# Two self-attention layers, two batch-normalised convolutions and a covariance-based normalisation

A Trainium2 kernel in raw Bass, and a series of changes to it. Each change is traced through the code, then its result is given.

The kernel holds eight 64-channel images of 16 by 16 as four pairs on 128 partitions and runs `ITERS` = 8 attention steps, one per layer and pair. TensorE issues projections, scores, transposed scores and mixes; VectorE takes maxima and moves results out of PSUM; ScalarE runs the exponentials and logarithms; GpSimd splits operands and computes the softmax shifts. After the attention come two convolutions with batch statistics and a small elimination on a covariance matrix. The eight PSUM banks are shared by hand under names such as `pb_rep`, `pb_v`, `pb_s`, `pb_t` and `pb_conv`. Each engine runs its own stream, and only semaphore counts order one engine against another.

## The inputs

The reference program's inputs, by name, type and shape:

~~~text
x: float32 [8, 64, 16, 16]
L0_conv_Wq: float32 [8, 64]
L0_conv_bq: float32 [8]
L0_conv_Wk: float32 [8, 64]
L0_conv_bk: float32 [8]
L0_conv_Wv: float32 [32, 64]
L0_conv_bv: float32 [32]
L0_conv_Wo: float32 [64, 32]
L0_conv_bo: float32 [64]
L0_conv_gamma: float32 [1]
L1_conv_Wq: float32 [8, 64]
L1_conv_bq: float32 [8]
L1_conv_Wk: float32 [8, 64]
L1_conv_bk: float32 [8]
L1_conv_Wv: float32 [64, 64]
L1_conv_bv: float32 [64]
L2_conv_gamma0: float32 [64]
L2_conv_beta0: float32 [64]
L2_conv_w0: float32 [64, 64, 3, 3]
L2_conv_gamma1: float32 [64]
L2_conv_beta1: float32 [64]
L2_conv_w1: float32 [64, 64, 3, 3]
L3_conv_weight: float32 [4, 4, 16]
L3_conv_bias: float32 [4, 16]
~~~

## The kernel

This version passes the check below. Parts that the changes do not touch are left out, as marked.

~~~python
from contextlib import ExitStack
import concourse.bass as bass
import numpy as np
from concourse import mybir
F32 = mybir.dt.float32
F16 = mybir.dt.float16
BF16 = mybir.dt.bfloat16
U32 = mybir.dt.uint32
ALU = mybir.AluOpType
ACT = mybir.ActivationFunctionType
AX = mybir.AxisListType
P = 128
B, C, H, W = 8, 64, 16, 16
G = 2
PAIRS = B // G
N = H * W
CH = N // P
FREE = PAIRS * N
LAYERS = 2
ITERS = LAYERS * PAIRS
CQ = C // 8
CV = C // 2
PARTS = ((0, 0), (0, 1), (1, 0), (1, 1), (0, 2), (2, 0), (1, 2), (2, 1))
SPLIT = 3
BLOCK = 32
PART_ROWS = (0, 64, 96)
TAPS = 9
WP = W + 2
HALF = 512
Q = 4
CJ = C // Q
NTOT = B * N
BN_EPS = 1e-5
M2 = 2
WARM = (4, 13, 2, 9, 3, 15)
WARM_START = (6, 1, 2)
WARM_ATTENTION = (1, 1, 4, 2)
E_SQUARE_MIN = 1e-37
FP16_ROOM = 128.0
(P_BQK0, P_BQK1, P_GAMMA, P_BO, P_BV0, P_BV1, P_BNG0, P_BNB0, P_BNG1, P_BNB1,
 P_BIAS3) = range(11)
P_W3 = 11
P_COLS = P_W3 + Q * Q
K_ID = 0
K_MH = K_ID + P
K_FIRST = K_MH + 1
K_AVG = K_FIRST
K_DIF = K_AVG + P
K_REP = K_DIF + P
K_ONES = K_REP + P
K_MASKJ = K_ONES + P
K_HOT = K_MASKJ + C
K_EXPO = K_HOT + Q
K_EPSN = K_EXPO + Q
K_OWN = K_EPSN + Q * Q
K_COLS = K_OWN + G * P
A_P0, A_V0, A_O0, A_P1, A_V1 = (P * n for n in range(5))
A_COLS = 5 * P
# ... lines 59 to 78 left out
def selectors():
    out = np.zeros((P, 3, P), np.float16)
    out[:, 0] = np.eye(P)
    for g in range(G):
        for n, pair in enumerate(PARTS):
            for o in range(2):
                for ch in range(CQ):
                    row = PART_ROWS[pair[o]] + (o * G + g) * CQ + ch
                    out[row, 1 + o, g * C + n * CQ + ch] = 1.0
    return out
def build(nc, x, attn_w, params, consts, select, conv_w, out):
    with ExitStack() as ctx:
        def sb(name, shape, dt=F32):
            return ctx.enter_context(nc.sbuf_tensor(name, shape, dt))
        def sem(name):
            return ctx.enter_context(nc.semaphore(name))
# ... lines 95 to 156 left out
        res = sb("res", [P, PAIRS, N])
        banks = [ctx.enter_context(nc.psum_tensor(f"bank{n}", [P, HALF], F32)) for n in range(8)]
        pb_rep, pb_v, pb_pv = banks[0], banks[1], banks[3]
        pb_rows = pb_v[:, N:2 * N]
        pb_s, pb_t = [banks[n] for n in (2, 4, 5)], banks[6:8]
        pb_conv = [[banks[n] for n in ns] for ns in ((0, 1, 4, 5), (6, 7, 2, 0))]
        pb_small = banks[3]
        pb_e = banks[5]
        pb_yt = banks[4:6]
        pb_gram = banks[1]
        pb_out = pb_conv[1]
        pb_warm = banks[6]
        pb_q = banks[0]
        pb_mean = banks[7]
        R_COL = 64
        pb_taps = banks[2][:, N:N + C]
        pb_pivot = banks[1][:, N:N + 1]
        pb_bias = banks[4]
        pb_means = banks[2]
        x_in = [sem(f"x_in{n}") for n in range(PAIRS)]
        p0_in, vo0_in, aw1_in = sem("p0_in"), sem("vo0_in"), sem("aw1_in")
        prm_in, id_in, half_in, kst_in = sem("prm_in"), sem("id_in"), sem("half_in"), sem("kst_in")
        cw_in = [sem(f"cw_in{n}") for n in range(2)]
        pads_set = sem("pads_set")
        wv0_mm, wv0_set, const0_set = sem("wv0_mm"), sem("wv0_set"), sem("const0_set")
        gbo_set = sem("gbo_set")
# ... lines 183 to 219 left out
        dmean_out = sem("dmean_out")
        hot = kst[:, K_HOT:K_HOT + Q]
        block = ctx.enter_context(nc.Block())
        def x_of(i):
            lay, b = divmod(i, PAIRS)
            return xs[lay][:, b * N:(b + 1) * N]
        def wait_x(eng, i):
            if i < PAIRS:
                eng.wait_ge(x_in[i], 16)
            else:
                eng.wait_ge(x_out, i - PAIRS + 1)
        def mixed(i):
            return pb_pv[:, 0:N] if i < ITERS - 1 else pb_v[:, 0:N]
        def lanes(g):
            return slice(g * C, (g + 1) * C)
        def quarter(q):
            return slice(q * N, (q + 1) * N)
        def proj(i):
            return (banks[7] if i in (1, 3) else pb_pv)[:, N:2 * N]
        def bias_of(i):
            return P_BQK0 if i < PAIRS else P_BQK1
        def tops(t):
            return t.bitcast(BF16)[:, 1::2]
        def shifts_of(i, part):
            return shift[:, i % 2].rearrange("p u (g c) -> p g u c", g=G)[:, :, :, part]
        def shift_tops(i, part):
            view = shift[:, i % 2].bitcast(BF16)
            return view.rearrange("p u (g c) -> p g u c", g=G)[:, :, :, 2 * part + 1]
        def padded(t, rows, q):
            return t[rows, q, 1:H + 1, 1:W + 1]
        def img(ap):
            return ap.rearrange("p (r w) -> p r w", r=H)
        @block.sync
        def _(sp):
            sp.dma_start(xs[0][:, quarter(0)], x[:, quarter(0)]).then_inc(x_in[0], 16)
            sp.dma_start(prm[:], params).then_inc(prm_in, 16)
            sp.dma_start(xs[0][:, quarter(1)], x[:, quarter(1)]).then_inc(x_in[1], 16)
            sp.dma_start(half[:], select).then_inc(half_in, 16)
            for b in range(2, PAIRS):
                sp.dma_start(xs[0][:, quarter(b)], x[:, quarter(b)]).then_inc(x_in[b], 16)
            sp.dma_start(aw[:, A_P1:], attn_w[:, A_P1:]).then_inc(aw1_in, 16)
            sp.dma_start(kst[:, 0:K_FIRST], consts[:, 0:K_FIRST]).then_inc(id_in, 16)
            for n in range(2):
                sp.dma_start(cw[n][:], conv_w[n].rearrange("p (t c) -> p t c", t=TAPS)).then_inc(cw_in[n], 16)
            sp.dma_start(kst[:, K_FIRST:], consts[:, K_FIRST:]).then_inc(kst_in, 16)
            for k in range(2):
                sp.wait_ge(res_act, k + 1)
# ... lines 267 to 271 left out
        def _(pool):
            zeroed = [t[:].rearrange("p b r w -> p (b r w)").bitcast(U32) for t in conv_in[0] + conv_in[1]]
            nc.gpsimd.memset(shift[:], 0.0).then_inc(shift_set, 1)
            nc.gpsimd.memset(ones16[:], 1.0).then_inc(ones16_set, 1)
            nc.gpsimd.memset(zeroed[0], 0).then_inc(pads_set, 1)
            def later_parts(i):
                pool.wait_ge(part0_out, i + 1)
                pool.wait_ge(part2_out, i)
                some = cut[PART_ROWS[1]:P, i]
                nc.gpsimd.tensor_tensor(some, some, tops(some), ALU.subtract).then_inc(part1_out, 1)
                pool.wait_ge(part1_out, i + 1)
                some = cut[PART_ROWS[2]:P, i]
                nc.gpsimd.tensor_tensor(some, some, tops(some), ALU.subtract).then_inc(part2_out, 1)
            def shifts(i):
                pool.wait_ge(ln_out, i + 1)
                pool.wait_ge(part2_out, 2 if i == 0 else min(max(i + 2, PAIRS), ITERS))
                if i == 0:
                    pool.wait_ge(shift_set, 1)
                if i >= 2:
                    pool.wait_ge(rows_mm, i - 1)
                nc.gpsimd.tensor_tensor(shifts_of(i, 0), negmax[:, i % 2].rearrange("p (g u) -> p g u", g=G),
                                        lntot[:, i % 2].rearrange("p (g u) -> p g u", g=G),
                                        ALU.subtract).then_inc(shift0_out, 1)
                pool.wait_ge(shift0_out, i + 1)
                nc.gpsimd.tensor_tensor(shifts_of(i, 1), shifts_of(i, 0), shift_tops(i, 0),
                                        ALU.subtract).then_inc(shift1_out, 1)
                pool.wait_ge(shift1_out, i + 1)
                nc.gpsimd.tensor_tensor(shifts_of(i, 2), shifts_of(i, 1), shift_tops(i, 1),
                                        ALU.subtract).then_inc(shift_out, 1)
            pool.wait_ge(pads_set, 1)
            later_parts(1)
            shifts(0)
            pool.wait_ge(shift_out, 1)
            later_parts(2)
            later_parts(3)
            for i in range(ITERS - 1):
                shifts(i + 1)
                pool.wait_ge(shift_out, i + 2)
                if PAIRS <= i + 3 < ITERS:
                    later_parts(i + 3)
                if 1 <= i < len(zeroed):
                    pool.wait_ge(part2_out, min(max(i + 4, PAIRS), ITERS))
                    nc.gpsimd.memset(zeroed[i], 0).then_inc(pads_set, 1)
                    pool.wait_ge(pads_set, i + 1)
            pool.wait_ge(prm_in, 16)
            pool.wait_ge(x_out, PAIRS)
            nc.gpsimd.tensor_scalar(base[:], x_of(ITERS - 1), prm[:, P_BV1:P_BV1 + 1], 1.0,
                                    ALU.add, ALU.mult).then_inc(base_out, 1)
            pool.wait_ge(base_out, 1)
            pool.wait_ge(id_in, 16)
            mh = kst[:, K_MH:K_MH + 1]
            for n in range(2):
                pool.wait_ge(sign_out, n + 1)
                pool.wait_ge(pow2_out, n + 1)
                nc.gpsimd.tensor_scalar(taps[n][:], sign[n][:], bn_t[n][:, 2:3], 1.0,
                                        ALU.mult, ALU.mult).then_inc(taps_out, 1)
            for n in range(2):
                pool.wait_ge(var_out, n + 1)
                if n == 1:
                    pool.wait_ge(lo1_out, PAIRS - 1)
                nc.gpsimd.tensor_tensor(rstd[n][:], mv[n][:, 1:2], mh, ALU.pow).then_inc(rstd_out, 1)
                pool.wait_ge(rstd_out, n + 1)
                pool.wait_ge(z0_out, n + 1)
                nc.gpsimd.tensor_tensor(bn_s[n][:], bn_t[n][:, 4:5], rstd[n][:], ALU.mult).then_inc(scale_out, 1)
                pool.wait_ge(scale_out, n + 1)
                nc.gpsimd.tensor_tensor(bn_b[n][:], mv[n][:, 0:1], bn_s[n][:], ALU.mult).then_inc(shift_part, 1)
                pool.wait_ge(shift_part, n + 1)
                nc.gpsimd.tensor_tensor(bn_b[n][:], bn_t[n][:, 5:6], bn_b[n][:], ALU.subtract).then_inc(shift0_set, 1)
                pool.wait_ge(shift0_set, n + 1)
                for q in range(1, PAIRS):
# ... lines 342 to 351 left out
            pool.wait_ge(pivot_out, 1)
            nc.gpsimd.tensor_tensor(root[:], pivot[:, 0:2], kst[:, K_EXPO:K_EXPO + 2], ALU.pow).then_inc(root_out, 1)
            pool.wait_ge(root_out, 1)
            pool.wait_ge(pivot_out, 2)
            nc.gpsimd.tensor_tensor(root2[:], pivot[:, 2:3], expo[2], ALU.pow).then_inc(root2_out, 1)
            pool.wait_ge(root2_out, 1)
            pool.wait_ge(pivot_out, 3)
            nc.gpsimd.tensor_tensor(piv[:], pivot[:, 3:4], expo[3], ALU.pow).then_inc(piv_out, 1)
        @block.scalar
        def _(act):
            act.dma_start(aw[:, A_P0:A_V0], attn_w[:, A_P0:A_V0]).then_inc(p0_in, 16)
            act.dma_start(aw[:, A_V0:A_P1], attn_w[:, A_V0:A_P1]).then_inc(vo0_in, 16)
            nc.scalar.preload_act_table_set("natural_log_exp_and_others")
            act.wait_ge(prm_in, 16)
            def value_weights():
                nc.scalar.activation(gbo[:], prm[:, P_BO:P_BO + 1], ACT.Identity,
                                     scale=prm[:, P_GAMMA:P_GAMMA + 1]).then_inc(gbo_set, 1)
                act.wait_ge(wv0_mm, 1)
                nc.scalar.activation(wv0[:], pb_e[:, 0:P], ACT.Identity,
                                     scale=prm[:, P_GAMMA:P_GAMMA + 1]).then_inc(wv0_set, 1)
                act.wait_ge(gbo_set, 1)
                nc.scalar.activation(const0[:], pb_e[:, P:P + 1], ACT.Identity, scale=prm[:, P_GAMMA:P_GAMMA + 1],
                                     bias=gbo[:]).then_inc(const0_set, 1)
            def totals(i, g):
# ... lines 376 to 378 left out
                for t in range(CH):
                    n = g * CH + t
                    part = pb_s[(2 * i + g) % 3][:, t * N:(t + 1) * N]
                    nc.scalar.activation(part, part, ACT.Exp,
                                         bias=negmax[:, i % 2, n:n + 1],
                                         accum_out=total[:, i % 2, n:n + 1]).then_inc(total_out, 1)
                if g == 1:
                    act.wait_ge(total_out, 4 * i + 4)
                    nc.scalar.activation(lntot[:, i % 2, :], total[:, i % 2, :], ACT.Ln).then_inc(ln_out, 1)
            def exps(i):
                if i >= 2:
                    act.wait_ge(pv_mm, i - 1)
                for g in range(G):
                    act.wait_ge(t_mm, 2 * i + g + 1)
                    nc.scalar.activation(probs[:, i % 2, g], pb_t[g][:].rearrange("p (t n) -> p t n", t=CH),
                                         ACT.Exp).then_inc(exp_out, 1)
            def shift_rows(i):
                act.wait_ge(rows_mm, i + 1)
                if i >= 2:
                    act.wait_ge(t_mm, 2 * (i - 1))
                nc.scalar.activation(shift_t[:, i % 2, :], pb_rows, ACT.Identity).then_inc(rows_out, 1)
            value_weights()
            totals(0, 0)
# ... lines 402 to 481 left out
        def _(pe):
            mm = nc.tensor.matmul
            ident = kst[:, K_ID:K_ID + P]
            def value_weights():
                pe.wait_ge(vo0_in, 16)
                pe.wait_ge(prm_in, 16)
                mm(pb_e[:, 0:P], aw[0:C, A_V0:A_V0 + P], aw[0:C, A_O0:A_O0 + P], start=True, stop=True)
                mm(pb_e[:, P:P + 1], aw[0:C, A_O0:A_O0 + P], prm[0:C, P_BV0:P_BV0 + 1],
                   start=True, stop=True).then_inc(wv0_mm, 1)
            one = nc.const_aps.tensor(1.0, (P, 1), BF16)
            filler, filled = one.to_broadcast([P, P]), one.to_broadcast([P, HALF])
            def keep_warm(count, bank=pb_warm):
                for _ in range(count):
                    mm(bank[:], filler, filled, start=True, stop=True)
            def project(i):
                wait_x(pe, i)
                if i in (0, PAIRS):
                    pe.wait_ge(p0_in if i == 0 else aw1_in, 16)
                if i >= 2:
                    pe.wait_ge(part0_out, i - 1 if i < PAIRS else i)
                w = A_P0 if i < PAIRS else A_P1
                mm(proj(i), aw[:, w:w + P], x_of(i), start=True, stop=True).then_inc(proj_mm, 1)
            def replicate(i):
                pe.wait_ge(part2_out, i + 1)
                if i == 0:
                    pe.wait_ge(half_in, 16)
                else:
                    pe.wait_ge(qk_out, i)
                for o in range(2):
                    last = mm(pb_rep[:, o * N:(o + 1) * N], half[:, 1 + o, :], tops(cut[:, i]), start=True, stop=True)
                last.then_inc(rep_mm, 1)
            def values(i):
                if i >= PAIRS:
                    wait_x(pe, i)
                if i >= 1:
                    pe.wait_ge(v_out, i)
                    pe.wait_ge(rows_out, i)
                if i == 0:
                    pe.wait_ge(wv0_set, 1)
                wv = wv0[:] if i < PAIRS else aw[:, A_V1:A_V1 + P]
                for t in range(CH):
                    last = mm(pb_v[:, t * P:(t + 1) * P], x_of(i)[:, t * P:(t + 1) * P], wv,
                              start=True, stop=True)
                last.then_inc(v_mm, 1)
            def scores(i):
                pe.wait_ge(qk_out, i + 1)
                for g in range(G):
                    unit = 2 * i + g
                    if unit >= 3:
                        pe.wait_ge(total_out, CH * (unit - 2))
                    if unit == 2:
                        pe.wait_ge(const0_set, 1)
                for t in range(CH):
                    for g in range(G):
                        rows = slice(C * g, C * (g + 1))
                        last = mm(pb_s[(2 * i + g) % 3][:, t * N:(t + 1) * N], qk[rows, i, 0, t * P:(t + 1) * P],
                                  qk[rows, i, 1, :], start=True, stop=True)
                        if t == CH - 1:
                            last.then_inc(s_mm, 1)
            def scores_t(i):
                if i == 0:
# ... lines 543 to 546 left out
                for t in range(CH):
                    for g in range(G):
                        rows = slice(C * g, C * (g + 1))
                        mm(pb_t[g][:, t * N:(t + 1) * N], qk[rows, i, 1, t * P:(t + 1) * P],
                           qk[rows, i, 0, :], start=(t == 0), stop=False, skip_group_check=True)
                pe.wait_ge(rows_out, i + 1)
                for g in range(G):
                    rows = slice(C * g, C * (g + 1))
                    mm(pb_t[g][:].rearrange("p (t n) -> p t n", t=CH), ones16[rows, :],
                       shift_t[rows, i % 2, :].unsqueeze(1).to_broadcast([C, CH, N]),
                       start=False, stop=True, skip_group_check=True).then_inc(t_mm, 1)
            def shifts_to_rows(i):
                pe.wait_ge(shift_out, i + 1)
                pe.wait_ge(v_out, i + 1)
                tops = shift[:, i % 2].bitcast(BF16)
                for u in range(CH):
                    last = mm(pb_rows[:, u * P:(u + 1) * P], tops[:, u, 1::2], half[:, 0, :], start=True, stop=True)
                last.then_inc(rows_mm, 1)
            def mix(i):
                pe.wait_ge(v_out, i + 1)
                if i < ITERS - 1:
                    pe.wait_ge(part0_out, min(max(i + 4, PAIRS), ITERS))
                    if i >= 1:
                        pe.wait_ge(x_out, i)
                else:
                    pe.wait_ge(rows_out, ITERS)
                    pe.wait_ge(base_out, 1)
                    pe.wait_ge(id_in, 16)
                    mm(mixed(i), ident, base[:], start=True, stop=False, skip_group_check=True)
                for g in range(G):
                    pe.wait_ge(exp_out, 2 * i + g + 1)
                    for t in range(CH):
                        last = mm(mixed(i)[g * C:(g + 1) * C], vt[:, i % 2, t, g * C:(g + 1) * C],
                                  probs[:, i % 2, g, t, :], start=(t == 0 and i < ITERS - 1), stop=(t == CH - 1),
                                  skip_group_check=(i == ITERS - 1))
                last.then_inc(pv_mm, 1)
            keep_warm(WARM_START[0], pb_t[0])
            project(0)
            project(1)
            keep_warm(WARM_START[1], pb_t[0])
            replicate(0)
            value_weights()
            scores(0)
            project(2)
            replicate(1)
            values(0)
            scores(1)
            project(3)
            keep_warm(WARM_START[2], pb_t[0])
            shifts_to_rows(0)
            scores_t(0)
            values(1)
            replicate(2)
            for i in range(ITERS):
                if PAIRS <= i + 3 < ITERS:
                    project(i + 3)
                if i + 2 < ITERS:
                    scores(i + 2)
                else:
                    keep_warm(WARM_ATTENTION[i + 2 - ITERS], pb_rep)
                if i + 1 < ITERS:
                    shifts_to_rows(i + 1)
                if i == ITERS - 2:
                    scores_t(ITERS - 1)
                mix(i)
                if i + 2 < ITERS:
                    values(i + 2)
                if i + 3 < ITERS:
                    replicate(i + 3)
                if i + 1 < ITERS - 1:
                    scores_t(i + 1)
            def combine(n, some):
                for g in range(G):
                    last = mm(pb_small[:, (PAIRS * g + some.start) * 6:(PAIRS * g + some.stop) * 6],
                              kst[:, K_OWN + g * P:K_OWN + (g + 1) * P],
                              stats[n][:, some.start * 6:some.stop * 6], start=True, stop=True)
                if some.stop == PAIRS:
                    last.then_inc(comb_mm, 1)
            def conv_taps(n, q, some):
                for k in some:
                    dy, dx = divmod(k, 3)
                    for g in range(G):
                        last = mm(img(pb_conv[n][q][lanes(g), 0:N]), taps[n][:, k, :],
                                  conv_in[n][g][:, q, dy:dy + H, dx:dx + W],
                                  start=(k == 0), stop=(k == TAPS - 1))
                if k == TAPS - 1:
                    last.then_inc(conv_mm, 1)
            def inputs_ready(n, q):
                pe.wait_ge(lo0_out, n * PAIRS + q + 1)
                if q == 0:
                    pe.wait_ge(lo1_first, n + 1)
                else:
                    pe.wait_ge(lo1_out, n * (PAIRS - 1) + q)
            def conv(n, q):
                inputs_ready(n, q)
                conv_taps(n, q, range(TAPS))
            def transposed(q):
                pe.wait_ge(yc_out, q + 1)
                if q >= 2:
                    pe.wait_ge(yt_out, q - 1)
                for k in range(2):
                    col = (2 * q + k) * P
                    last = nc.tensor.transpose(pb_yt[q % 2][:, k * P:(k + 1) * P], yc[:, col:col + P], ident)
                last.then_inc(yt_mm, 1)
            def gram(q):
                pe.wait_ge(yt_out, q + 1)
                for k in range(2 * q, 2 * q + 2):
                    for g in range(G):
                        last = mm(pb_gram[lanes(g), 0:C], yt[:, k, g, 0:C], yt[:, k, g, :],
                                  start=(k == 0), stop=(k == FREE // P - 1), skip_group_check=True)
                if q == PAIRS - 1:
                    last.then_inc(gram_mm, 1)
            pe.wait_ge(kst_in, 16)
            pe.wait_ge(wabs_out, 2)
            for n in range(2):
                last = mm(pb_mean[:, n:n + 1], kst[:, K_ONES:K_ONES + P], wabs[n][:],
                          start=True, stop=True)
            last.then_inc(e_mm, 1)
            pe.wait_ge(x_out, ITERS - 1)
            pe.wait_ge(stats0_out, PAIRS - 1)
            combine(0, range(PAIRS - 1))
            pe.wait_ge(last_stats, 1)
            combine(0, range(PAIRS - 1, PAIRS))
            keep_warm(WARM[1], pb_q)
            pe.wait_ge(taps_out, 1)
            pe.wait_ge(x_last, 1)
            for q in range(PAIRS):
                conv(0, q)
            pe.wait_ge(eps1_set, 1)
            pe.wait_ge(stats_out, PAIRS - 1)
            combine(1, range(PAIRS - 1))
            pe.wait_ge(stats_out, PAIRS)
            combine(1, range(PAIRS - 1, PAIRS))
            pe.wait_ge(taps_out, 2)
            for k in range(TAPS):
                last = mm(pb_taps, half[:, 0, :], taps[1][:, k, :], start=(k == 0), stop=(k == TAPS - 1))
            last.then_inc(tap_mm, 1)
            keep_warm(WARM[3])
            pe.wait_ge(z0_out, 2)
            mm(pb_small[:, R_COL:R_COL + Q * Q], kst[:, K_REP:K_REP + P], kst[:, K_EPSN:K_EPSN + Q * Q],
               start=True, stop=False, skip_group_check=True)
            conv(1, 0)
            pe.wait_ge(tap_sum_out, 1)
            pe.wait_ge(act_out, PAIRS)
            pe.wait_ge(hi0_out, PAIRS + 2)
            mm(pb_pivot, tap_all[:].rearrange("p g c -> p (g c)"), act_sum[:],
               start=True, stop=True).then_inc(pivot_mm, 1)
            conv(1, 1)
            conv(1, 2)
            inputs_ready(1, PAIRS - 1)
            conv_taps(1, PAIRS - 1, range(0, 5))
            transposed(0)
            transposed(1)
            conv_taps(1, PAIRS - 1, range(5, TAPS))
            gram(0)
            transposed(2)
            gram(1)
# ... lines 704 to 707 left out
            pe.wait_ge(sum_out, 1)
            mm(pb_means[:, 0:Q], kst[:, K_REP:K_REP + P], sum_q[:], start=True, stop=True).then_inc(means_mm, 1)
            mm(pb_bias[:, 0:1], kst[:, K_AVG:K_AVG + P], sum_all[:], start=True, stop=True).then_inc(sum_mm, 1)
            pe.wait_ge(cov_out, 1)
            mm(pb_small[:, R_COL:R_COL + Q * Q], kst[:, K_REP:K_REP + P],
               cov_q[:].rearrange("p i r -> p (i r)"), start=False, stop=True,
               skip_group_check=True).then_inc(cov_mm, 1)
            keep_warm(WARM[5])
            pe.wait_ge(fw_out, 1)
            weights = final_w[:].rearrange("p q j -> p (q j)")
            for k in range(0, PAIRS, 2):
                pe.wait_ge(zc_out, k + 2)
                for g in range(G):
                    for half_out in range(2):
                        last = mm(pb_out[k + g][lanes(half_out), 0:N], weights[lanes(g)],
                                  zc[lanes(g), quarter(k + half_out)], start=True, stop=True)
                    last.then_inc(fin_mm, 1)
        @block.vector
        def _(dve):
            ve = nc.vector
            steps = [0]
            def step(ins):
                ins.then_inc(dve_step, 1)
                steps[0] += 1
                dve.wait_ge(dve_step, steps[0])
            dve.wait_ge(prm_in, 16)
            def power_of_two(n):
                t, col = bn_t[n], (P_BNG0, P_BNG1)[n]
                step(ve.tensor_reduce(t[:, 0:1], prm[:, col:col + 2], AX.X, ALU.max, apply_absolute_value=True))
                step(ve.tensor_scalar(t[:, 1:2], t[:, 0:1], 1e-30, 1.0 / FP16_ROOM, ALU.max, ALU.mult))
                step(ve.tensor_scalar(t[:, 2:3].bitcast(U32), t[:, 1:2].bitcast(U32), 0x7F800000, None,
                                      ALU.bitwise_and))
                ve.reciprocal(t[:, 3:4], t[:, 2:3]).then_inc(pow2_out, 1)
                dve.wait_ge(pow2_out, n + 1)
                step(ve.tensor_scalar(t[:, 4:6], prm[:, col:col + 2], t[:, 3:4], None, ALU.mult))
            def weight_sum(n):
                dve.wait_ge(cw_in[n], 16)
                ve.tensor_reduce(wabs[n][:], cw[n][:], AX.XY, ALU.add,
                                 apply_absolute_value=True).then_inc(wabs_out, 1)
            def maxima(i, g):
                if i >= 2:
                    dve.wait_ge(shift_out, i - 1)
                dve.wait_ge(s_mm, 2 * i + g + 1)
                ve.tensor_reduce(negmax[:, i % 2, g * CH:(g + 1) * CH],
                                 pb_s[(2 * i + g) % 3][:].rearrange("p (t n) -> p t n", t=CH),
                                 AX.X, ALU.max, negate=True).then_inc(max_out, 1)
            def first_parts(i):
                dve.wait_ge(proj_mm, i + 1)
                bias = bias_of(i)
                ve.tensor_scalar(cut[:, i], proj(i), prm[:, bias:bias + 1], None, ALU.add).then_inc(part0_out, 1)
            def later_parts(i):
                dve.wait_ge(part0_out, i + 1)
                some = cut[PART_ROWS[1]:P, i]
                ve.tensor_tensor(some, some, tops(some), ALU.subtract).then_inc(part1_out, 1)
                dve.wait_ge(part1_out, i + 1)
                some = cut[PART_ROWS[2]:P, i]
                ve.tensor_tensor(some, some, tops(some), ALU.subtract).then_inc(part2_out, 1)
            def queries_keys(i):
                dve.wait_ge(rep_mm, i + 1)
                ve.tensor_copy(qk[:, i].rearrange("p o n -> p (o n)"), pb_rep[:]).then_inc(qk_out, 1)
            def values_out(i):
                dve.wait_ge(v_mm, i + 1)
                if i >= 2:
                    dve.wait_ge(pv_mm, i - 1)
                ve.tensor_copy(vt[:, i % 2],
                               pb_v[:, 0:CH * P].rearrange("p (t c) -> p t c", t=CH)).then_inc(v_out, 1)
            def add_shortcut(i):
                lay, b = divmod(i, PAIRS)
                dve.wait_ge(pv_mm, i + 1)
                if i == 0:
                    dve.wait_ge(const0_set, 1)
                const = const0[:] if lay == 0 else prm[:, P_BV1:P_BV1 + 1]
                cols = slice(b * N, (b + 1) * N)
                ve.scalar_tensor_tensor(xs[lay + 1][:, cols], mixed(i), const, xs[lay][:, cols],
                                        ALU.add, ALU.add).then_inc(x_out, 1)
            def statistics(b):
                dve.wait_ge(x_out, ITERS - PAIRS + b + 1)
                some = stats[0][:, 6 * b:6 * b + 6]
                ve.bn_stats(some, xs[LAYERS][:, b * N:(b + 1) * N]).then_inc(stats0_out if b else stats0_raw, 1)
                if b == 0:
                    dve.wait_ge(stats0_raw, 1)
                    ve.tensor_scalar(some[:, M2:M2 + 1], some[:, M2:M2 + 1], BN_EPS * PAIRS * N, None,
                                     ALU.add).then_inc(stats0_out, 1)
            first_parts(0)
            later_parts(0)
            first_parts(1)
            queries_keys(0)
            maxima(0, 0)
            maxima(0, 1)
            queries_keys(1)
            first_parts(2)
            maxima(1, 0)
            values_out(0)
            maxima(1, 1)
            first_parts(3)
            power_of_two(0)
            queries_keys(2)
            for i in range(ITERS):
                if i >= 1:
                    add_shortcut(i - 1)
                if i + 1 < ITERS:
                    values_out(i + 1)
                if i >= 1 and i + 2 < ITERS:
                    queries_keys(i + 2)
                if PAIRS <= i + 3 < ITERS:
                    first_parts(i + 3)
                if i + 2 < ITERS:
                    maxima(i + 2, 0)
                    maxima(i + 2, 1)
                if i >= PAIRS + 1:
                    statistics(i - PAIRS - 1)
                if i == ITERS - 2:
                    for n in range(2):
                        weight_sum(n)
                    power_of_two(1)
            ve.tensor_copy(tt[:, :, Q:2 * Q],
                           prm[:, P_W3:P_W3 + Q * Q].rearrange("p (i r) -> p i r", i=Q)).then_inc(w3_set, 1)
            dve.wait_ge(pv_mm, ITERS)
            ve.bn_stats(stats[0][:, 6 * 3:], mixed(ITERS - 1)).then_inc(last_stats, 1)
            dve.wait_ge(last_stats, 1)
            dve.wait_ge(kst_in, 16)
            def first_inputs(n):
                if n == 1:
                    dve.wait_ge(lo1_first, 1)
                step(ve.tensor_scalar(act32[:, quarter(0)], z0[n][:], rstd[n][:], bn_t[n][:, 5:6],
                                      ALU.mult, ALU.add))
                ve.tensor_scalar(padded(conv_in[n][1], lanes(1), 0), img(act32[lanes(1), quarter(0)]), 0.0, None,
                                 ALU.max).then_inc(hi1_first, 1)
                for g, done, lo_out in ((1, (hi1_first, n + 1), lo1_first), (0, (hi0_out, n * PAIRS + 1), lo0_out)):
# ... lines 837 to 841 left out
            def high_parts(n, q):
                dve.wait_ge(act_out, n * (PAIRS - 1) + q)
                if q == 1:
                    ve.tensor_copy(padded(conv_in[n][1], lanes(1), q),
                                   img(act32[lanes(1), quarter(q)])).then_inc(hi1_dve, 1)
                else:
                    ve.tensor_copy(padded(conv_in[n][0], lanes(0), q),
                                   img(act32[lanes(0), quarter(q)])).then_inc(hi0_out, 1)
            def low_part(n, q):
                dve.wait_ge(hi0_out, n * PAIRS + q + 1)
                ve.tensor_tensor(padded(conv_in[n][0], lanes(1), q), img(act32[lanes(0), quarter(q)]),
                                 padded(conv_in[n][0], lanes(0), q), ALU.subtract).then_inc(lo0_out, 1)
            def conv0_statistics(q):
                dve.wait_ge(conv_mm, q + 1)
                ve.bn_stats(stats[1][:, 6 * q:6 * q + 6], pb_conv[0][q][:, 0:N]).then_inc(stats_out, 1)
            for n in range(2):
                if n == 0:
                    dve.wait_ge(e_mm, 1)
                    step(ve.tensor_copy(emean[:], pb_mean[:, 0:2]))
                    step(ve.tensor_tensor(esq[:], emean[:, 0:1], emean[:, 0:1], ALU.mult))
                dve.wait_ge(comb_mm, n + 1)
                ve.bn_aggr(mv[n][:], pb_small[:, 0:2 * 6 * PAIRS]).then_inc(var_out, 1)
                dve.wait_ge(var_out, n + 1)
                t = bn_t[n]
                src = xs[LAYERS][:, quarter(0)] if n == 0 else pb_conv[0][0][:, 0:N]
                ve.tensor_scalar(z0[n][:], src, mv[n][:, 0:1], bn_t[n][:, 4:5], ALU.subtract,
                                 ALU.mult).then_inc(z0_out, 1)
                dve.wait_ge(rstd_out, n + 1)
                dve.wait_ge(z0_out, n + 1)
                dve.wait_ge(pads_set, 4)
                first_inputs(n)
                high_parts(n, 1)
                low_part(n, 1)
                if n == 0:
# ... lines 876 to 884 left out
                    ve.tensor_tensor(stats[1][:, M2:M2 + 1], stats[1][:, M2:M2 + 1], eps1[:],
                                     ALU.add).then_inc(eps1_set, 1)
                    conv0_statistics(1)
                    ve.tensor_scalar(nscale[:], emean[:, 1:2], -1.0 / (G * N), None, ALU.mult).then_inc(pivot_set, 1)
                    ve.tensor_scalar(nxm[:], mv[0][:, 0:1], -1.0, None, ALU.mult).then_inc(pivot_set, 1)
                    conv0_statistics(2)
                    conv0_statistics(3)
# ... lines 892 to 903 left out
            step(ve.tensor_reduce(sum_all[:], sums[:], AX.X, ALU.add))
            ve.tensor_scalar(sum_q[:], hot, sum_all[:], None, ALU.mult).then_inc(sum_out, 1)
            dve.wait_ge(gram_mm, 1)
            step(ve.tensor_tensor(gmask[:].rearrange("p q j -> p (q j)"), pb_gram[:, 0:C],
                                  kst[:, K_MASKJ:K_MASKJ + C], ALU.mult))
            step(ve.tensor_reduce(cov[:, 0:Q], gmask[:], AX.X, ALU.add))
            ve.tensor_tensor(cov_q[:], cov[:].unsqueeze(1).to_broadcast([P, Q, Q]),
                             hot.unsqueeze(2).to_broadcast([P, Q, Q]),
                             ALU.mult).then_inc(cov_out, 1)
            dve.wait_ge(means_mm, 1)
            step(ve.tensor_copy(means[:], pb_means[:, 0:Q]))
            step(ve.tensor_tensor(dd[:], means[:].unsqueeze(2).to_broadcast([P, Q, Q]),
                                  means[:].unsqueeze(1).to_broadcast([P, Q, Q]), ALU.mult))
            dve.wait_ge(cov_mm, 1)
            dve.wait_ge(w3_set, 1)
            rep = pb_small[:, R_COL:R_COL + Q * Q].rearrange("p (i r) -> p i r", i=Q)
            step(ve.tensor_tensor(tt[:, :, 0:Q], rep, dd[:], ALU.subtract))
            def products(j):
                left, cols = Q - 1 - j, 2 * Q - 1 - j
                row = tt[:, j:j + 1, j + 1:].to_broadcast([P, left, cols])
                lij = tt[:, j, j + 1:Q].unsqueeze(2).to_broadcast([P, left, cols])
                return tt[:, j + 1:, j + 1:], upd[:, j + 1:, j + 1:], row, lij
            below, some, row, lij = products(0)
            step(ve.tensor_tensor(some, row, lij, ALU.mult))
            ve.scalar_tensor_tensor(below, below, tt[:, 0, 0:1], some,
                                    ALU.mult, ALU.subtract).then_inc(pivot_out, 1)
            for j in range(1, Q - 1):
                below, some, row, lij = products(j)
# ... lines 932 to 949 left out
def kernel(**inputs):
# ... lines 951 to 953 left out
    def halves(m):
        return np.concatenate([m, m], axis=0)
    def diagonal(m, rows=C):
        out = np.zeros((P, P), m.dtype)
        out[0:m.shape[0], 0:m.shape[1]] = m
        out[rows:rows + m.shape[0], C:C + m.shape[1]] = m
        return out
    x = a["x"].reshape(G, PAIRS, C, N).transpose(0, 2, 1, 3).reshape(P, FREE)
    def projection(wq, wk):
        out = np.zeros((P, P // BLOCK, 2, G, CQ), wq.dtype)
        for g in range(G):
            rows = slice(g * C, (g + 1) * C)
            out[rows, :, 0, g] = wq.T[:, None, :]
            out[rows, :, 1, g] = wk.T[:, None, :]
        return out.reshape(P, P)
# ... lines 969 to 993 left out
    t = {name: nc.dram_tensor(name, v.shape, mybir.dt.from_np(v.dtype), kind="ExternalInput").ap()
         for name, v in arrays.items()}
    out = nc.dram_tensor("out", (P, FREE), F32, kind="ExternalOutput").ap()
# ... lines 997 to 1003 left out
~~~

## The check

Each version is built for the chip and then run in the instruction-level simulator with its race detector on. The run must end, and the outputs must be finite and agree with the reference within bounds. A version can fail by a data race (a PSUM bank conflict among them), a semaphore race, a deadlock, NaN or inf, wrong values, a read of memory that it has not written, or a refusal by the build. The simulator fills memory that was never written with NaN and refuses most reads of bytes that still belong to an earlier tile.

## Change 1, to the kernel above

~~~diff
--- before.py
+++ after.py
@@ -34,7 +34,6 @@
 M2 = 2
 WARM = (4, 13, 2, 9, 3, 15)
 WARM_START = (6, 1, 2)
-WARM_ATTENTION = (1, 1, 4, 2)
 E_SQUARE_MIN = 1e-37
 FP16_ROOM = 128.0
 (P_BQK0, P_BQK1, P_GAMMA, P_BO, P_BV0, P_BV1, P_BNG0, P_BNB0, P_BNG1, P_BNB1,
@@ -305,6 +304,12 @@
             later_parts(2)
             later_parts(3)
             for i in range(ITERS - 1):
+                if i == ITERS - 2:
+                    pool.wait_ge(prm_in, 16)
+                    pool.wait_ge(x_out, PAIRS)
+                    nc.gpsimd.tensor_scalar(base[:], x_of(ITERS - 1), prm[:, P_BV1:P_BV1 + 1], 1.0,
+                                            ALU.add, ALU.mult).then_inc(base_out, 1)
+                    pool.wait_ge(base_out, 1)
                 shifts(i + 1)
                 pool.wait_ge(shift_out, i + 2)
                 if PAIRS <= i + 3 < ITERS:
@@ -313,11 +318,6 @@
                     pool.wait_ge(part2_out, min(max(i + 4, PAIRS), ITERS))
                     nc.gpsimd.memset(zeroed[i], 0).then_inc(pads_set, 1)
                     pool.wait_ge(pads_set, i + 1)
-            pool.wait_ge(prm_in, 16)
-            pool.wait_ge(x_out, PAIRS)
-            nc.gpsimd.tensor_scalar(base[:], x_of(ITERS - 1), prm[:, P_BV1:P_BV1 + 1], 1.0,
-                                    ALU.add, ALU.mult).then_inc(base_out, 1)
-            pool.wait_ge(base_out, 1)
             pool.wait_ge(id_in, 16)
             mh = kst[:, K_MH:K_MH + 1]
             for n in range(2):
@@ -568,11 +568,6 @@
                     pe.wait_ge(part0_out, min(max(i + 4, PAIRS), ITERS))
                     if i >= 1:
                         pe.wait_ge(x_out, i)
-                else:
-                    pe.wait_ge(rows_out, ITERS)
-                    pe.wait_ge(base_out, 1)
-                    pe.wait_ge(id_in, 16)
-                    mm(mixed(i), ident, base[:], start=True, stop=False, skip_group_check=True)
                 for g in range(G):
                     pe.wait_ge(exp_out, 2 * i + g + 1)
                     for t in range(CH):
@@ -580,6 +575,18 @@
                                   probs[:, i % 2, g, t, :], start=(t == 0 and i < ITERS - 1), stop=(t == CH - 1),
                                   skip_group_check=(i == ITERS - 1))
                 last.then_inc(pv_mm, 1)
+            def last_shortcut():
+                pe.wait_ge(base_out, 1)
+                pe.wait_ge(id_in, 16)
+                mm(mixed(ITERS - 1), ident, base[:], start=True, stop=False, skip_group_check=True)
+            def weight_means():
+                pe.wait_ge(kst_in, 16)
+                pe.wait_ge(wabs_out, 2)
+                pe.wait_ge(total_out, 2 * CH * (ITERS - 1))
+                for n in range(2):
+                    last = mm(pb_mean[:, n:n + 1], kst[:, K_ONES:K_ONES + P], wabs[n][:],
+                              start=True, stop=True)
+                last.then_inc(e_mm, 1)
             keep_warm(WARM_START[0], pb_t[0])
             project(0)
             project(1)
@@ -602,8 +609,9 @@
                     project(i + 3)
                 if i + 2 < ITERS:
                     scores(i + 2)
-                else:
-                    keep_warm(WARM_ATTENTION[i + 2 - ITERS], pb_rep)
+                if i == ITERS - 2:
+                    last_shortcut()
+                    weight_means()
                 if i + 1 < ITERS:
                     shifts_to_rows(i + 1)
                 if i == ITERS - 2:
@@ -656,18 +664,12 @@
                                   start=(k == 0), stop=(k == FREE // P - 1), skip_group_check=True)
                 if q == PAIRS - 1:
                     last.then_inc(gram_mm, 1)
-            pe.wait_ge(kst_in, 16)
-            pe.wait_ge(wabs_out, 2)
-            for n in range(2):
-                last = mm(pb_mean[:, n:n + 1], kst[:, K_ONES:K_ONES + P], wabs[n][:],
-                          start=True, stop=True)
-            last.then_inc(e_mm, 1)
             pe.wait_ge(x_out, ITERS - 1)
             pe.wait_ge(stats0_out, PAIRS - 1)
             combine(0, range(PAIRS - 1))
             pe.wait_ge(last_stats, 1)
             combine(0, range(PAIRS - 1, PAIRS))
-            keep_warm(WARM[1], pb_q)
+            keep_warm(WARM[1])
             pe.wait_ge(taps_out, 1)
             pe.wait_ge(x_last, 1)
             for q in range(PAIRS):
@@ -788,6 +790,10 @@
                     dve.wait_ge(stats0_raw, 1)
                     ve.tensor_scalar(some[:, M2:M2 + 1], some[:, M2:M2 + 1], BN_EPS * PAIRS * N, None,
                                      ALU.add).then_inc(stats0_out, 1)
+            def mean_squares():
+                dve.wait_ge(e_mm, 1)
+                step(ve.tensor_copy(emean[:], pb_mean[:, 0:2]))
+                step(ve.tensor_tensor(esq[:], emean[:, 0:1], emean[:, 0:1], ALU.mult))
             first_parts(0)
             later_parts(0)
             first_parts(1)
@@ -814,14 +820,16 @@
                 if i + 2 < ITERS:
                     maxima(i + 2, 0)
                     maxima(i + 2, 1)
+                if i == PAIRS + 1:
+                    for n in range(2):
+                        weight_sum(n)
                 if i >= PAIRS + 1:
                     statistics(i - PAIRS - 1)
                 if i == ITERS - 2:
-                    for n in range(2):
-                        weight_sum(n)
                     power_of_two(1)
-            ve.tensor_copy(tt[:, :, Q:2 * Q],
-                           prm[:, P_W3:P_W3 + Q * Q].rearrange("p (i r) -> p i r", i=Q)).then_inc(w3_set, 1)
+                    ve.tensor_copy(tt[:, :, Q:2 * Q],
+                                   prm[:, P_W3:P_W3 + Q * Q].rearrange("p (i r) -> p i r", i=Q)).then_inc(w3_set, 1)
+                    mean_squares()
             dve.wait_ge(pv_mm, ITERS)
             ve.bn_stats(stats[0][:, 6 * 3:], mixed(ITERS - 1)).then_inc(last_stats, 1)
             dve.wait_ge(last_stats, 1)
@@ -855,10 +863,6 @@
                 dve.wait_ge(conv_mm, q + 1)
                 ve.bn_stats(stats[1][:, 6 * q:6 * q + 6], pb_conv[0][q][:, 0:N]).then_inc(stats_out, 1)
             for n in range(2):
-                if n == 0:
-                    dve.wait_ge(e_mm, 1)
-                    step(ve.tensor_copy(emean[:], pb_mean[:, 0:2]))
-                    step(ve.tensor_tensor(esq[:], emean[:, 0:1], emean[:, 0:1], ALU.mult))
                 dve.wait_ge(comb_mm, n + 1)
                 ve.bn_aggr(mv[n][:], pb_small[:, 0:2 * 6 * PAIRS]).then_inc(var_out, 1)
                 dve.wait_ge(var_out, n + 1)
~~~

The change moves the `base` computation, its identity matmul, the weight means and their VectorE work into the attention loop, and drops `WARM_ATTENTION`. Two things are to be checked: whether `pb_v[:, 0:N]` is free at `last_shortcut` and keeps `base` accumulable through `shifts_to_rows(ITERS - 1)`, and whether `pb_mean` in `banks[7]` is ordered against the uses of `pb_t[1]`.

`last_shortcut` writes `pb_v[:, 0:N]` in `banks[1]`, where `values(7)` left its result. It waits for `base_out` and `id_in`; `v_out` at 8, which reports `values_out(7)`, is waited for in `shifts_to_rows(7)`, after it. That function then writes `pb_rows` in the same bank with `start=True`, which clears the whole bank's written bits (the Trainium skill, "PSUM — Partial Sum Buffer"), so `mix(7)` overwrites `base`. Both faults come later: `values_out(7)` is queued behind `statistics(0)` and `add_shortcut(5)`, and `mix(7)` follows `mix(6)`, which waits for `exps(6)`.

`scores_t(6)` fills `pb_t[1]`, which is `banks[7]`, and brings `t_mm` to 14. `weight_means` then writes two columns of `pb_mean`, also `banks[7]`. Its `total_out` count, 2 * 2 * 7 = 28, reports `totals(6, 1)`, which precedes `exps(6)` through `ln_out`, `shift_out` and `rows_out`. `exps(6)` reads `banks[7]` for `g == 1` on `t_mm` at 14, a count that does not cover `weight_means`. TensorE's write and ScalarE's read of that bank are unordered.

Verdict: it fails with a data race.

Result: the version failed with a data race.

~~~text
PsumBankConflict: PSUM bank conflict (core 0): Activation READ(bank7) and the earlier PE WRITE(bank7) both use PSUM bank 7, partitions 0-31, and nothing orders them: the earlier instruction is PE instruction #166 and engine Activation is only synchronized with PE instructions through #163. Two engines may not access one 2048-byte PSUM bank within the same 32-partition quadrant at the same time, reads included and whether or not their bytes overlap (here partitions 0-127 on PE and 0-127 on Activation): the bank is one single-ported RAM per partition and the hardware does not arbitrate. On trn2 the NEFF runs to completion and NRT reports TRAINIUM_NC_ERROR_TYPE_PSUM_COLLISION (NRT_EXEC_COMPLETED_WITH_ERR, code 1004), a colliding read can return corrupted data and a colliding Activation or DVE write is mostly dropped; measured for every pairing of a PE write, an Activation read or write and a DVE read or write in one block, clean across quadrants and across banks. Order the two with a semaphore wait, or put them on different banks. (neuron-cc's scheduler fences such pairs, in a pass concourse does not run; Tile serializes the accesses to each PSUM bank.)
[cut]
~~~

## Change 2, to the kernel above

~~~diff
--- before.py
+++ after.py
@@ -34,7 +34,6 @@
 M2 = 2
 WARM = (4, 13, 2, 9, 3, 15)
 WARM_START = (6, 1, 2)
-WARM_ATTENTION = (1, 1, 4, 2)
 E_SQUARE_MIN = 1e-37
 FP16_ROOM = 128.0
 (P_BQK0, P_BQK1, P_GAMMA, P_BO, P_BV0, P_BV1, P_BNG0, P_BNB0, P_BNG1, P_BNB1,
@@ -166,8 +165,7 @@
         pb_gram = banks[1]
         pb_out = pb_conv[1]
         pb_warm = banks[6]
-        pb_q = banks[0]
-        pb_mean = banks[7]
+        pb_mean = banks[4]
         R_COL = 64
         pb_taps = banks[2][:, N:N + C]
         pb_pivot = banks[1][:, N:N + 1]
@@ -229,7 +227,7 @@
             else:
                 eng.wait_ge(x_out, i - PAIRS + 1)
         def mixed(i):
-            return pb_pv[:, 0:N] if i < ITERS - 1 else pb_v[:, 0:N]
+            return pb_pv[:, 0:N] if i < ITERS - 1 else pb_rep[:, 0:N]
         def lanes(g):
             return slice(g * C, (g + 1) * C)
         def quarter(q):
@@ -305,6 +303,12 @@
             later_parts(2)
             later_parts(3)
             for i in range(ITERS - 1):
+                if i == ITERS - 2:
+                    pool.wait_ge(prm_in, 16)
+                    pool.wait_ge(x_out, PAIRS)
+                    nc.gpsimd.tensor_scalar(base[:], x_of(ITERS - 1), prm[:, P_BV1:P_BV1 + 1], 1.0,
+                                            ALU.add, ALU.mult).then_inc(base_out, 1)
+                    pool.wait_ge(base_out, 1)
                 shifts(i + 1)
                 pool.wait_ge(shift_out, i + 2)
                 if PAIRS <= i + 3 < ITERS:
@@ -313,11 +317,6 @@
                     pool.wait_ge(part2_out, min(max(i + 4, PAIRS), ITERS))
                     nc.gpsimd.memset(zeroed[i], 0).then_inc(pads_set, 1)
                     pool.wait_ge(pads_set, i + 1)
-            pool.wait_ge(prm_in, 16)
-            pool.wait_ge(x_out, PAIRS)
-            nc.gpsimd.tensor_scalar(base[:], x_of(ITERS - 1), prm[:, P_BV1:P_BV1 + 1], 1.0,
-                                    ALU.add, ALU.mult).then_inc(base_out, 1)
-            pool.wait_ge(base_out, 1)
             pool.wait_ge(id_in, 16)
             mh = kst[:, K_MH:K_MH + 1]
             for n in range(2):
@@ -568,11 +567,6 @@
                     pe.wait_ge(part0_out, min(max(i + 4, PAIRS), ITERS))
                     if i >= 1:
                         pe.wait_ge(x_out, i)
-                else:
-                    pe.wait_ge(rows_out, ITERS)
-                    pe.wait_ge(base_out, 1)
-                    pe.wait_ge(id_in, 16)
-                    mm(mixed(i), ident, base[:], start=True, stop=False, skip_group_check=True)
                 for g in range(G):
                     pe.wait_ge(exp_out, 2 * i + g + 1)
                     for t in range(CH):
@@ -580,6 +574,18 @@
                                   probs[:, i % 2, g, t, :], start=(t == 0 and i < ITERS - 1), stop=(t == CH - 1),
                                   skip_group_check=(i == ITERS - 1))
                 last.then_inc(pv_mm, 1)
+            def last_shortcut():
+                pe.wait_ge(base_out, 1)
+                pe.wait_ge(id_in, 16)
+                mm(mixed(ITERS - 1), ident, base[:], start=True, stop=False, skip_group_check=True)
+            def weight_means():
+                pe.wait_ge(kst_in, 16)
+                pe.wait_ge(wabs_out, 2)
+                pe.wait_ge(total_out, 2 * CH * (ITERS - 1))
+                for n in range(2):
+                    last = mm(pb_mean[:, n:n + 1], kst[:, K_ONES:K_ONES + P], wabs[n][:],
+                              start=True, stop=True)
+                last.then_inc(e_mm, 1)
             keep_warm(WARM_START[0], pb_t[0])
             project(0)
             project(1)
@@ -602,8 +608,9 @@
                     project(i + 3)
                 if i + 2 < ITERS:
                     scores(i + 2)
-                else:
-                    keep_warm(WARM_ATTENTION[i + 2 - ITERS], pb_rep)
+                if i == ITERS - 2:
+                    last_shortcut()
+                    weight_means()
                 if i + 1 < ITERS:
                     shifts_to_rows(i + 1)
                 if i == ITERS - 2:
@@ -656,18 +663,12 @@
                                   start=(k == 0), stop=(k == FREE // P - 1), skip_group_check=True)
                 if q == PAIRS - 1:
                     last.then_inc(gram_mm, 1)
-            pe.wait_ge(kst_in, 16)
-            pe.wait_ge(wabs_out, 2)
-            for n in range(2):
-                last = mm(pb_mean[:, n:n + 1], kst[:, K_ONES:K_ONES + P], wabs[n][:],
-                          start=True, stop=True)
-            last.then_inc(e_mm, 1)
             pe.wait_ge(x_out, ITERS - 1)
             pe.wait_ge(stats0_out, PAIRS - 1)
             combine(0, range(PAIRS - 1))
             pe.wait_ge(last_stats, 1)
             combine(0, range(PAIRS - 1, PAIRS))
-            keep_warm(WARM[1], pb_q)
+            keep_warm(WARM[1])
             pe.wait_ge(taps_out, 1)
             pe.wait_ge(x_last, 1)
             for q in range(PAIRS):
@@ -788,6 +789,10 @@
                     dve.wait_ge(stats0_raw, 1)
                     ve.tensor_scalar(some[:, M2:M2 + 1], some[:, M2:M2 + 1], BN_EPS * PAIRS * N, None,
                                      ALU.add).then_inc(stats0_out, 1)
+            def mean_squares():
+                dve.wait_ge(e_mm, 1)
+                step(ve.tensor_copy(emean[:], pb_mean[:, 0:2]))
+                step(ve.tensor_tensor(esq[:], emean[:, 0:1], emean[:, 0:1], ALU.mult))
             first_parts(0)
             later_parts(0)
             first_parts(1)
@@ -814,6 +819,9 @@
                 if i + 2 < ITERS:
                     maxima(i + 2, 0)
                     maxima(i + 2, 1)
+                if i == PAIRS + 1:
+                    for n in range(2):
+                        weight_sum(n)
                 if i >= PAIRS + 1:
                     statistics(i - PAIRS - 1)
                 if i == ITERS - 2:
~~~

The change moves the `base` work and weight-mean matmuls into the attention loop, puts `mixed(ITERS - 1)` in `pb_rep` and `pb_mean` in `banks[4]`, and adds earlier `weight_sum` calls beside the existing ones. Two things are to be checked: whether `pb_rep` is free at `last_shortcut` and holds `base` until `mix(ITERS - 1)`, and whether `wabs_out` orders every write of `wabs` against `weight_means`.

`replicate(7)`, issued at `i == 4`, fills `pb_rep`; `queries_keys(7)` copies it out and brings `qk_out` to 8, and `scores(7)` at `i == 5` waits for that count. `last_shortcut` at `i == 6` finds `banks[0]` free. Behind it `shifts_to_rows(7)` writes `banks[1]`, `scores_t(7)` writes `banks[6:8]` and `mix(6)` writes `banks[3]`, so `base` stays accumulable for `mix(7)`, whose `start` is False.

VectorE runs both `weight_sum` calls at `i == PAIRS + 1`, which brings `wabs_out` to 2 and meets that wait in `weight_means`. At `i == ITERS - 2` it runs both again. Ahead of those it has waited for `pv_mm` at 6 from `mix(5)` and `v_mm` at 8 from `values(7)`, both issued before `weight_means`. `e_mm` reports the reads, and `dve.wait_ge(e_mm, 1)` stands in the later `for n in range(2)` loop.

The second `weight_sum(0)` therefore rewrites `wabs[0]` unordered against the matmul that reads it. It stores equal sums, so a chip would not be harmed; the race rule is broken.

Verdict: it fails with a data race.

Result: the version failed with a data race.

~~~text
RaceCondition: Single-core race (core 0)
WRITE(wabs0) without proper synchronization with prior op READ(wabs0) which is PE instruction #165, but this WRITE is only synchronized with PE instructions through #157.
Prior Instruction I-769 :  PE Matmult wait:S[total_out]>=28 out=[dt.float32@bank4_set:[[512, 128], [1, 1]]] in=[dt.float32@wabs0_set:[[1, 128], [1, 1]], dt.float32@kst_set+513:[[985, 128], [1, 128]]] start_tensor_calc=True stop_tensor_calc=True tile_size=(128, 128) tile_position=(0, 0) 
Current Instruction I-1220 : DVE TensorReduce wait:S[cw_in0]>=16 out=[dt.float32@wabs0_set:[[1, 128], [1, 1]]] in=[dt.float32@cw0_set:[[576, 128], [64, 9], [1, 64]]] op=AluOpType.add axis=AxisListType.XY apply_absolute_value=True  update:S[wabs_out]++1
~~~

## Change 3, to the kernel above

~~~diff
--- before.py
+++ after.py
@@ -34,7 +34,6 @@
 M2 = 2
 WARM = (4, 13, 2, 9, 3, 15)
 WARM_START = (6, 1, 2)
-WARM_ATTENTION = (1, 1, 4, 2)
 E_SQUARE_MIN = 1e-37
 FP16_ROOM = 128.0
 (P_BQK0, P_BQK1, P_GAMMA, P_BO, P_BV0, P_BV1, P_BNG0, P_BNB0, P_BNG1, P_BNB1,
@@ -166,8 +165,7 @@
         pb_gram = banks[1]
         pb_out = pb_conv[1]
         pb_warm = banks[6]
-        pb_q = banks[0]
-        pb_mean = banks[7]
+        pb_mean = banks[4]
         R_COL = 64
         pb_taps = banks[2][:, N:N + C]
         pb_pivot = banks[1][:, N:N + 1]
@@ -229,7 +227,7 @@
             else:
                 eng.wait_ge(x_out, i - PAIRS + 1)
         def mixed(i):
-            return pb_pv[:, 0:N] if i < ITERS - 1 else pb_v[:, 0:N]
+            return pb_pv[:, 0:N] if i < ITERS - 1 else pb_rep[:, 0:N]
         def lanes(g):
             return slice(g * C, (g + 1) * C)
         def quarter(q):
@@ -305,6 +303,12 @@
             later_parts(2)
             later_parts(3)
             for i in range(ITERS - 1):
+                if i == ITERS - 2:
+                    pool.wait_ge(prm_in, 16)
+                    pool.wait_ge(x_out, PAIRS)
+                    nc.gpsimd.tensor_scalar(base[:], x_of(ITERS - 1), prm[:, P_BV1:P_BV1 + 1], 1.0,
+                                            ALU.add, ALU.mult).then_inc(base_out, 1)
+                    pool.wait_ge(base_out, 1)
                 shifts(i + 1)
                 pool.wait_ge(shift_out, i + 2)
                 if PAIRS <= i + 3 < ITERS:
@@ -580,6 +584,18 @@
                                   probs[:, i % 2, g, t, :], start=(t == 0 and i < ITERS - 1), stop=(t == CH - 1),
                                   skip_group_check=(i == ITERS - 1))
                 last.then_inc(pv_mm, 1)
+            def last_shortcut():
+                pe.wait_ge(base_out, 1)
+                pe.wait_ge(id_in, 16)
+                mm(mixed(ITERS - 1), ident, base[:], start=True, stop=False, skip_group_check=True)
+            def weight_means():
+                pe.wait_ge(kst_in, 16)
+                pe.wait_ge(wabs_out, 2)
+                pe.wait_ge(total_out, 2 * CH * (ITERS - 1))
+                for n in range(2):
+                    last = mm(pb_mean[:, n:n + 1], kst[:, K_ONES:K_ONES + P], wabs[n][:],
+                              start=True, stop=True)
+                last.then_inc(e_mm, 1)
             keep_warm(WARM_START[0], pb_t[0])
             project(0)
             project(1)
@@ -602,8 +618,9 @@
                     project(i + 3)
                 if i + 2 < ITERS:
                     scores(i + 2)
-                else:
-                    keep_warm(WARM_ATTENTION[i + 2 - ITERS], pb_rep)
+                if i == ITERS - 2:
+                    last_shortcut()
+                    weight_means()
                 if i + 1 < ITERS:
                     shifts_to_rows(i + 1)
                 if i == ITERS - 2:
@@ -656,18 +673,12 @@
                                   start=(k == 0), stop=(k == FREE // P - 1), skip_group_check=True)
                 if q == PAIRS - 1:
                     last.then_inc(gram_mm, 1)
-            pe.wait_ge(kst_in, 16)
-            pe.wait_ge(wabs_out, 2)
-            for n in range(2):
-                last = mm(pb_mean[:, n:n + 1], kst[:, K_ONES:K_ONES + P], wabs[n][:],
-                          start=True, stop=True)
-            last.then_inc(e_mm, 1)
             pe.wait_ge(x_out, ITERS - 1)
             pe.wait_ge(stats0_out, PAIRS - 1)
             combine(0, range(PAIRS - 1))
             pe.wait_ge(last_stats, 1)
             combine(0, range(PAIRS - 1, PAIRS))
-            keep_warm(WARM[1], pb_q)
+            keep_warm(WARM[1])
             pe.wait_ge(taps_out, 1)
             pe.wait_ge(x_last, 1)
             for q in range(PAIRS):
@@ -788,6 +799,10 @@
                     dve.wait_ge(stats0_raw, 1)
                     ve.tensor_scalar(some[:, M2:M2 + 1], some[:, M2:M2 + 1], BN_EPS * PAIRS * N, None,
                                      ALU.add).then_inc(stats0_out, 1)
+            def mean_squares():
+                dve.wait_ge(e_mm, 1)
+                step(ve.tensor_copy(emean[:], pb_mean[:, 0:2]))
+                step(ve.tensor_tensor(esq[:], emean[:, 0:1], emean[:, 0:1], ALU.mult))
             first_parts(0)
             later_parts(0)
             first_parts(1)
@@ -814,14 +829,16 @@
                 if i + 2 < ITERS:
                     maxima(i + 2, 0)
                     maxima(i + 2, 1)
+                if i == PAIRS + 1:
+                    for n in range(2):
+                        weight_sum(n)
                 if i >= PAIRS + 1:
                     statistics(i - PAIRS - 1)
                 if i == ITERS - 2:
-                    for n in range(2):
-                        weight_sum(n)
                     power_of_two(1)
-            ve.tensor_copy(tt[:, :, Q:2 * Q],
-                           prm[:, P_W3:P_W3 + Q * Q].rearrange("p (i r) -> p i r", i=Q)).then_inc(w3_set, 1)
+                    ve.tensor_copy(tt[:, :, Q:2 * Q],
+                                   prm[:, P_W3:P_W3 + Q * Q].rearrange("p (i r) -> p i r", i=Q)).then_inc(w3_set, 1)
+                    mean_squares()
             dve.wait_ge(pv_mm, ITERS)
             ve.bn_stats(stats[0][:, 6 * 3:], mixed(ITERS - 1)).then_inc(last_stats, 1)
             dve.wait_ge(last_stats, 1)
@@ -855,10 +872,6 @@
                 dve.wait_ge(conv_mm, q + 1)
                 ve.bn_stats(stats[1][:, 6 * q:6 * q + 6], pb_conv[0][q][:, 0:N]).then_inc(stats_out, 1)
             for n in range(2):
-                if n == 0:
-                    dve.wait_ge(e_mm, 1)
-                    step(ve.tensor_copy(emean[:], pb_mean[:, 0:2]))
-                    step(ve.tensor_tensor(esq[:], emean[:, 0:1], emean[:, 0:1], ALU.mult))
                 dve.wait_ge(comb_mm, n + 1)
                 ve.bn_aggr(mv[n][:], pb_small[:, 0:2 * 6 * PAIRS]).then_inc(var_out, 1)
                 dve.wait_ge(var_out, n + 1)
~~~

The change adds earlier copies of the `base` computation and its identity matmul, keeping the old ones, moves the weight-mean work into the attention loop, and reassigns `mixed(ITERS - 1)` and `pb_mean`. Two things are to be checked: whether every write of `base` is ordered against both TensorE reads by `base_out`, and whether `total_out` shows `banks[4]` free of `pb_s` uses when `weight_means` writes `pb_mean`.

GpSimd writes `base` at `i == ITERS - 2` and again after the loop. TensorE reads it in `last_shortcut` and once more in `mix(7)`, each behind `pe.wait_ge(base_out, 1)`, which the first write meets. The second write stands behind `shifts(7)`, whose wait for `rows_mm` at 6 reports `shifts_to_rows(5)` and whose `ln_out` at 8 rests on `scores(7)`. TensorE issues both before `last_shortcut`. The block's own waits are `prm_in` and `x_out` at 4. The rewrite of `base` is thus unordered against the read in `last_shortcut`. The read in `mix(7)` is unordered too, but it is later on TensorE and needs `rows_out` at 8, which follows `shifts(7)`.

`pb_s` cycles through banks 2, 4 and 5, and unit 13, which is `totals(6, 1)`, is the last in `banks[4]`. Fourteen units of two increments make 28, the `total_out` count in `weight_means`, so that bank is free.

Both writes store equal sums, so a chip would not be harmed, but the race on `base` remains.

Verdict: it fails with a data race.

Result: the version failed with a data race.

~~~text
RaceCondition: Single-core race (core 0)
WRITE(base) without proper synchronization with prior op READ(base) which is PE instruction #164, but this WRITE is only synchronized with PE instructions through #151.
Prior Instruction I-769 :  PE Matmult wait:S[id_in]>=16 out=[dt.float32@bank0_set:[[512, 128], [1, 256]]] in=[dt.float32@base_set:[[256, 128], [1, 256]], dt.float32@kst_set:[[985, 128], [1, 128]]] start_tensor_calc=True stop_tensor_calc=False tile_size=(128, 128) tile_position=(0, 0) 
[cut]
~~~
